# A change to a kernel

A Trainium2 kernel in raw Bass. Each change is traced through the code before it is run; then its result is given, and at the end why.

## The inputs

The reference program's inputs, by name, type and shape:

~~~text
x: float32 [8, 1024, 128]
adj: int32 [8, 1024, 1024]
L0_gnn_W: float32 [128, 128]
L0_gnn_a: float32 [256, 1]
L0_ffn_gamma: float32 [128]
L0_ffn_beta: float32 [128]
L0_ffn_Wr: float32 [128, 8]
L0_ffn_br: float32 [8]
L0_ffn_W1: float32 [8, 128, 256]
L0_ffn_b1: float32 [8, 256]
L0_ffn_W2: float32 [8, 256, 128]
L0_ffn_b2: float32 [8, 128]
L1_gnn_a0: float32 [128]
L1_gnn_a1: float32 [128]
L1_gnn_a2: float32 [128]
L1_gnn_a3: float32 [128]
L1_ffn_Wr: float32 [128, 8]
L1_ffn_br: float32 [8]
L1_ffn_W1: float32 [8, 128, 128]
L1_ffn_b1: float32 [8, 128]
L1_ffn_g1: float32 [8, 128]
L1_ffn_be1: float32 [8, 128]
L1_ffn_m1: float32 [8, 128]
L1_ffn_v1: float32 [8, 128]
L1_ffn_W2: float32 [8, 128, 128]
L1_ffn_b2: float32 [8, 128]
L1_ffn_g2: float32 [8, 128]
L1_ffn_be2: float32 [8, 128]
L1_ffn_m2: float32 [8, 128]
L1_ffn_v2: float32 [8, 128]
L1_ffn_Wo: float32 [8, 128, 128]
L1_ffn_bo: float32 [8, 128]
~~~

## The kernel

This version passes the check below. Parts that the changes do not touch are left out, as marked.

~~~python
from contextlib import ExitStack
from itertools import accumulate
import concourse.bass as bass
from concourse import mybir
F32 = mybir.dt.float32
BF16 = mybir.dt.bfloat16
I32 = mybir.dt.int32
ALU = mybir.AluOpType
ACT = mybir.ActivationFunctionType
AX_X = mybir.AxisListType.X
P = 128
# ... lines 12 to 18 stand in the diff
    def __init__(self):
        self.base, self.n = 0, 0
    def next(self):
        self.n += 1
        return self.base + self.n
    def now(self):
        return self.base + self.n
    def loop(self, turn, per):
        self.start, self.per = self.base + self.n, per
        self.base, self.n = self.start + turn * per, 0
    def end(self, turns):
        assert self.n == self.per, (self.n, self.per)
        self.base, self.n = self.start + turns * self.per, 0
def wait(eng, sem, value):
    if not isinstance(value, int) or value > 0:
        eng.wait_ge(sem, value)
def reached(n, k):
    return not isinstance(n, int) or n >= k
def program(nc, x, adj, p, out):
    B, N, D = x.shape
    NT = N // P
    E = p["L0_ffn_W1"].shape[0]
    HID = p["L0_ffn_W1"].shape[2]
    HC = HID // P
    assert D == P and N == 2 * HALF and HID == 2 * P and E * HID == 2 * N and E * P == N and N == NT * P
    with ExitStack() as whole:
        sems = []
        def sem(name):
            sems.append(name)
            return whole.enter_context(nc.semaphore(name))
        def sb(name, shape, dt=F32, ctx=whole):
            return ctx.enter_context(nc.sbuf_tensor(name, shape, dt))
        X = sb("X", [P, B * N])
        ident = sb("ident", [P, P])
        identb = sb("identb", [P, P], BF16)
        blockI = sb("blockI", [P, P], BF16)
        ones = sb("ones", [P, P], BF16)
        pick = sb("pick", [P, E * P], BF16)
        minus_half = sb("minus_half", [P, B * NT])
        eps_all = sb("eps_all", [P, B * NT])
        half8, eps8 = minus_half[:, 0:NT], eps_all[:, 0:NT]
        order = sb("order", [P, E])
        WIDE = P + 2 + E
        Wg = sb("Wg", [P, WIDE])
        gb = sb("gb", [P, 2])
        W1 = sb("W1", [P, E * HID])
        W2 = sb("W2", [P, E * HC * P])
        Wr0 = sb("Wr0", [P, E])
        br0 = sb("br0", [P, E])
        b20 = sb("b20", [P, E * P])
        V1 = sb("V1", [P, E * P])
        V2 = sb("V2", [P, E * P])
        Vo = sb("Vo", [P, E * P])
        Wr1 = sb("Wr1", [P, E])
        br1 = sb("br1", [P, E])
        bo1 = sb("bo1", [E, P])
        names = ([("L0_ffn_b1", E * HC), ("L0_ffn_gamma", 1), ("L0_ffn_beta", 1)]
                 + [(f"L1_gnn_a{k}", 1) for k in range(4)]
                 + [(f"L1_ffn_{n}", E) for n in ("b1", "g1", "be1", "m1", "v1", "b2", "g2", "be2", "m2", "v2")])
        at, R = {}, 0
        for n, rows in names:
            at[n] = R
            R += rows
        prow = sb("prow", [R, P])
        pcol = sb("pcol", [P, R])
        bn = sb("bn", [P, 4 * E])
        XTN = sb("XTN", [P, B * N])
        flag = sb("flag", [1, 1], I32)
        most = sb("most", [P, B * NT])
        minus1, blocked = sb("minus1", [P, 1]), sb("blocked", [P, 1])
        minusb = sb("minusb", [P, P], BF16)
        kept_x = nc.dram_tensor("kept_x", [B, P, N], F32).ap()
        kept_masks = nc.dram_tensor("masks", [B, P, NT * N], BF16).ap()
        held = sem("held")
        x_loaded, par_loaded = [sem(f"x_loaded{b}") for b in range(4)], sem("par_loaded")
        late_loaded = sem("late_loaded")
        adj_loaded = [sem(f"adj_loaded{i}") for i in range(NT)]
        loads = [(W1[:, :].rearrange("d (e h) -> d e h", e=E), p["L0_ffn_W1"].rearrange("e d h -> d e h")),
                 (W2[:, :].rearrange("h (e c d) -> h e c d", e=E, c=HC),
                  p["L0_ffn_W2"].rearrange("e (c h) d -> h e c d", c=HC)),
# ... lines 99 to 215 left out
        TAKEN, TO_READY, UNTIL_READY = 5, 10, 11
        with ExitStack() as ctx:
# ... lines 218 to 242 left out
            before = tile("before", [P, P], BF16)
# ... lines 244 to 271 left out
            (lg_ps, lg_read, dd_ready, share_ready, ch_ready, rk_ps, rk_read, at_ready, cstep, masks, table_step,
             tail_ready, tails, zero_ready, before_ready) = (sem("b_" + n) for n in (
                 "lg_ps", "lg_read", "dd_ready", "share_ready", "ch_ready", "rk_ps", "rk_read", "at_ready", "const_step",
                 "masks", "table_step", "tail_ready", "tails", "zero_ready",
# ... lines 276 to 320 left out
            def masks_due(eng, b, t):
                if t < BY_VECTOR:
                    eng.wait_ge(nm_ready, b * BY_VECTOR + t + 1)
                else:
                    eng.wait_ge(nma_ready, b * (NT - BY_VECTOR) + t - BY_VECTOR + 1)
            @block.sync
            def _(sp):
# ... lines 328 to 334 left out
                def keep(b):
                    masks_due(sp, b, BY_VECTOR - 1)
# ... lines 337 to 424 left out
                sp.wait_ge(table_step, TAKEN)
                for k in range(NB):
# ... lines 427 to 429 left out
                    if k == RING:
                        sp.wait_ge(table_step, TO_READY)
# ... lines 432 to 446 left out
            def _(pool):
# ... lines 448 to 546 left out
                        pool.wait_ge(half_ready, 1)
                        pool.wait_ge(var_ready, 2)
                        g_.tensor_tensor(var[:, :], var[:, :], half[:, :], ALU.pow).then_inc(half_ready, 1)
                def send_pair(b, k):
                    send(b, (2 * k, 2 * k + 1))
                def gather(b, t):
                    for k in range(2):
                        col = b * 2 * NT + k * NT + t
                        g_.indirect_dma_start((y0, y1)[b][:, k * NT + t, :], None, sorted_y,
                                             bass.IndirectOffsetOnAxis(ap=ROW_I[:, col:col + 1], axis=0)).then_inc(early, 16)
                send_pair(LAST - 1, 0)
                send_pair(LAST - 1, 1)
                root_r(LAST)
                norm_r(LAST)
                for k in range(2, NT):
                    send_pair(LAST - 1, k)
                for k in range(NT):
                    send_pair(LAST, k)
                pool.wait_ge(table_step, UNTIL_READY)
                for q in range(2):
                    stored = pool.value_load(UNTIL[0:1, q:q + 1], min_val=16 * EARLY // 2, max_val=16 * ((NB + 1 - q) // 2))
                    hold(pool, yb_stored[q], stored)
                pool.wait_ge(x0_step, ROWS_STEP)
                for t in range(NT):
                    pool.wait_ge(turned, 18 + t // 2)
                    gather(0, t)
                pool.wait_ge(x0_done, X0_MEANS)
                g_.tensor_tensor(RS0[:, 0, :], MV0[:, :, 1], eps8, ALU.add).then_inc(x0_done, 1)
                pool.wait_ge(x0_done, X0_MEANS + 1)
                g_.tensor_tensor(RS0[:, 1, :], RS0[:, 0, :], half8, ALU.pow).then_inc(x0_done, 1)
                for q in range(2):
                    stored = pool.value_load(UNTIL[0:1, 2 + q:3 + q], min_val=16 * EARLY // 2, max_val=16 * ((NB + 1 - q) // 2))
                    hold(pool, yb_stored[q], stored)
                pool.wait_ge(early, 16 * 2 * NT)
                for t in range(NT):
                    if 40 + t <= NB:
                        pool.wait_ge(turned, 40 + t)
                    if t < NT - 2:
                        gather(1, t)
            @block.tensor
            def _(pe):
                def turn_x(b, h):
                    pe.wait_ge(x_loaded[b % 4], 16 * (b // 4 + 1))
                    if h == 0:
                        if b >= 1:
                            pe.wait_ge(h_ready[2], b)
                        if b >= 3 and not late_rank(b - 1):
                            pe.wait_ge(rk_read, b - 2)
                    elif b >= 1:
                        pe.wait_ge(f1r_ready, b)
                        if b == PCOL + 2:
                            pe.wait_ge(pcol_step, 2)
                    for t in range(4 * h, 4 * h + 4):
                        i = pe.transpose(M[h][:, t % 4 * P:(t % 4 + 1) * P], rows(b, t), ident[:, :])
                    i.then_inc(xnt_ps[h], 1)
                def project(b, k):
                    pe.wait_ge(xnt_ready[k > 0], b + 1)
                    if k == 0:
                        pe.wait_ge(xnt_ready[1], b + 1)
                    elif k == 2:
                        pe.wait_ge(h_ready[0], b + 1)
                    first, end = THIRD[k]
                    for t in range(first, end):
                        i = pe.matmul(MH[k][:, (t - first) * WIDE:(t - first + 1) * WIDE], XNT[:, t * P:(t + 1) * P], Wg[:, :],
                                      start=True, stop=True)
                    i.then_inc(h_ps[k], 1)
                def turn_f1(b):
                    pe.wait_ge(f2_ready, b + 1)
                    if b >= 2:
                        pe.wait_ge(x_added[1], b - 1)
                    pe.transpose(F1T[0:3 * NT, 0:P], F3[:, :, :].rearrange("p j t -> p (j t)"), identb[:, :]).then_inc(f1t_ps, 1)
                def turn_el(b, h):
                    pe.wait_ge(el_ready, 2 * b + h + 1)
                    if h == 0 and b + 2 < B:
                        pe.wait_ge(h_ready[2], b + 3)
                    elif h == 0:
                        pe.wait_ge(rk_read, b)
                    elif b + 2 < B:
                        pe.wait_ge(h_ready[1], b + 3)
                        if late_rank(b + 1):
                            pe.wait_ge(rk_read, b)
                    elif b == LAST:
                        pe.wait_ge(x_added[1], b)
                    for t in range(4 * h, 4 * h + 4):
                        i = pe.transpose(M[h][:, t % 4 * P:(t % 4 + 1) * P], EL[:, t * P:(t + 1) * P], ident[:, :])
                    i.then_inc(elt_ps[h], 1)
                def route(b, tiles):
                    pe.wait_ge(x_added[0], b + 1)
                    for t in tiles:
                        i = pe.matmul(M[0][:, t * E:(t + 1) * E], EL[:, t * P:(t + 1) * P], Wg[:, P + 2:WIDE], start=True, stop=True)
                    if tiles[-1] == NT - 1:
                        i.then_inc(lg_ps, 1)
                def rank(b):
                    pe.wait_ge(before_ready, 1)
                    pe.wait_ge(ch_ready, b + 1)
                    if late_rank(b + 2):
                        pe.wait_ge(h_ready[1], b + 4)
                    RK = ranks_of(b)
                    pe.matmul(RK[:, 0:(NT + 1) * E], before[:, :], CH[:, :, :], start=True, stop=False)
                    for t in range(NT):
                        later = NT - t
                        i = pe.matmul(RK[:, (t + 1) * E:(NT + 1) * E].rearrange("p (l e) -> p l e", e=E), ones[:, :],
                                      CH[:, t:t + 1, :].to_broadcast([P, later, E]), start=False, stop=(t == NT - 1))
                    i.then_inc(rk_ps, 1)
                def logits(g):
                    b, c = g // NT, g % NT
                    if c == 0:
                        pe.wait_ge(f1r_ready, b + 1)
                    if g >= 2:
                        pe.wait_ge(y_ready, g - 1)
                    t = T[g % 2]
                    for h in range(2):
                        for r in range(4 * h, 4 * h + 4):
                            if c == 0:
                                masks_due(pe, b, r)
                            pe.matmul(t[:, r * P:(r + 1) * P], NM[:, b % 2, r, c * P:(c + 1) * P],
                                      minusb[:, :], start=(r % 4 == 0), stop=False)
                            i = pe.matmul(t[:, r * P:(r + 1) * P], pick[:, r * P:(r + 1) * P], F1R[:, b % 2, :],
                                          start=False, stop=(r % 4 == 3))
                    i.then_inc(t_ready, 1)
                def attend(g, halves=(0, 1)):
                    b, c = g // NT, g % NT
                    pe.wait_ge(hs_ready, g + 1)
                    for h in halves:
                        if c == 0:
                            if b >= 1:
                                pe.wait_ge(el_ready, 2 * b - 1 + h)
                            pe.matmul(O[:, h * HALF:(h + 1) * HALF], ones[:, :], one_row[:, :], start=True, stop=False)
                        pe.matmul(O[:, h * HALF:(h + 1) * HALF], HS[:, g % 3, :], Y[:, g % 4, h * HALF:(h + 1) * HALF],
                                  start=False, stop=(c == NT - 1)).then_inc(pv_done, 1)
                pe.wait_ge(g_ready, 2)
                pe.matmul(T[0][:, 0:WIDE], EL[:, 0:P], Wg[:, :], start=True, stop=True)
                pe.matmul(T[0][:, WIDE:WIDE + E], EL[:, P:2 * P], Wr0[:, :], start=True, stop=True).then_inc(g_ps, 1)
                for h in range(2):
                    turn_x(0, h)
                pe.wait_ge(g_ready, 3)
                for k in range(3):
                    project(0, k)
                turn_f1(0)
                for g in range(G):
                    b, c = g // NT, g % NT
                    logits(g)
                    if c == 1 and b < LAST:
                        for h in range(2):
                            turn_x(b + 1, h)
                    if c == 2 and b < LAST:
                        for k in range(2):
                            project(b + 1, k)
                    if c == 3 and b < LAST:
                        project(b + 1, 2)
                    if c == 3 and late_rank(b):
                        rank(b - 2)
                    if c == 4 and b >= 1:
                        for h in range(2):
                            turn_el(b - 1, h)
                    if c == 5 and b >= 1:
                        route(b - 1, range(0, 4))
                    if c == 6 and b < LAST:
                        turn_f1(b + 1)
                    if c == 7 and b == PCOL:
                        pe.wait_ge(f1r_ready, PCOL + 2)
                        pe.wait_ge(par_loaded, 16 * len(loads))
                        pe.transpose(M[1][:, 0:R], prow[:, :], ident[0:R, 0:R]).then_inc(pcol_step, 1)
                    if g >= 3:
                        attend(g - 3)
                    if c == 0 and b >= LAST - 1:
                        rank(b - 2)
                    if b == LAST and c == 1:
                        pe.wait_ge(table_step, 1)
                        pe.matmul(M[1][:, 0:1], before[:, :], ubf[:, 0:1], start=True, stop=True).then_inc(table_step, 1)
                    if b == LAST and c == 2:
                        pe.wait_ge(table_step, 3)
                        pe.matmul(M[0][0:1, 0:EARLY], rel[:, :], hot[:, 0:EARLY], start=True, stop=True)
                        pe.matmul(M[0][0:1, EARLY:2 * EARLY], ef[:, :], hot[:, 0:EARLY], start=True, stop=True
                                  ).then_inc(table_step, 1)
# ... lines 722 to 755 left out
                def turn_x0(h):
                    pe.wait_ge(x0_done, X0_NORM)
                    pe.wait_ge(table_step, TO_READY)
# ... lines 759 to 761 left out
                def rank_blocks():
                    pe.wait_ge(table_step, TAKEN + 1)
                    pe.matmul(TB[:, E:E + 2], before[:, :], ubf[:, :], start=True, stop=True)
                    pe.matmul(TB[:, 0:E], ones[:, :], below[:, :], start=True, stop=True).then_inc(table_step, 1)
                def list_blocks():
                    pe.wait_ge(table_step, TAKEN + 3)
# ... lines 768 to 775 left out
                    pe.matmul(TC[0:1, 5 * NB + 2:5 * NB + 4], both[:, :], within[:, :], start=True, stop=True
                              ).then_inc(table_step, 1)
# ... lines 778 to 791 left out
                        route(LAST, range(NT))
                    if k == 3:
                        rank(LAST)
                    if k == 4:
                        rank_blocks()
                    if k == 5:
                        list_blocks()
                    if k in (TURN, TURN + 1):
                        turn_x0(k - TURN)
                result(NB - 1)
            @block.scalar
            def _(act):
                def copy_xnt(b, h):
                    act.wait_ge(xnt_ps[h], b + 1)
                    if b >= 1:
                        act.wait_ge(h_ps[2], b)
                    nc.scalar.copy(XNT[:, h * HALF:(h + 1) * HALF], M[h][:, :]).then_inc(xnt_ready[h], 1)
                def copy_h(b, k):
                    act.wait_ge(h_ps[k], b + 1)
                    if b >= 2:
                        act.wait_ge(hs_ready, (b - 1) * NT)
                        act.wait_ge(xg_ready, b - 1)
                    first, end = THIRD[k]
                    nc.scalar.copy(H[:, b % 2, first:end, :].rearrange("p t d -> p (t d)"), MH[k][:, 0:(end - first) * WIDE]
                                   ).then_inc(h_ready[k], 1)
                def relu(g):
                    b, c = g // NT, g % NT
                    act.wait_ge(t_ready, g + 1)
                    if c == 0:
                        act.wait_ge(f2_ready, b + 1)
                    if g >= 2:
                        act.wait_ge(y_ready, g - 1)
                    nc.scalar.activation(R4[:, g % 2, :], T[g % 2][:, :], ACT.Relu, bias=F2[:, b % 2, c:c + 1],
                                         scale=4.0).then_inc(r4_ready, 1)
                def prob(g):
                    act.wait_ge(y_ready, g + 1)
                    if g >= 4:
                        act.wait_ge(hs_ready, g - 3)
                    nc.scalar.activation(Y[:, g % 4, :], Y[:, g % 4, :], ACT.Exp, bias=NMX[:, g % 4:g % 4 + 1], scale=-1.0,
                                         accum_out=Z[:, g % 4:g % 4 + 1]).then_inc(pr_ready, 1)
                def convert(b, t):
                    act.wait_ge(adj_loaded[t], 16 * (b + 1))
                    if t == BY_VECTOR and b >= 2:
                        act.wait_ge(t_ready, (b - 1) * NT)
                        act.wait_ge(kept, 16 * (b - 1))
                    nc.scalar.activation(NM[:, b % 2, t, :], ADJ[:, t, :], ACT.Relu, bias=blocked[:, :], scale=BLOCKED
                                         ).then_inc(nma_ready, 1)
                def grown(b):
                    if b >= 1:
                        act.wait_ge(lg_ps, b)
                    for h in range(2):
                        act.wait_ge(pv_done, 2 * (b + 1) * NT - 1 + h)
                        nc.scalar.activation(EL[:, h * HALF:(h + 1) * HALF], O[:, h * HALF:(h + 1) * HALF], ACT.Exp,
                                             bias=minus1[:, :]).then_inc(ex_ready, 1)
                def weight(b):
                    act.wait_ge(dd_ready, 2 * b + 1)
                    if b >= 1:
                        act.wait_ge(share_ready, b)
                    nc.scalar.activation(ex[:, :], dd[:, :], ACT.Exp).then_inc(dd_ready, 1)
                expert = {}
                def first_weights(k):
                    if k == 0:
                        act.wait_ge(table_step, TAKEN)
                        act.wait_ge(kept, 16 * B)
                        act.wait_ge(par_loaded, 16 * len(loads))
                        act.wait_ge(pcol_step, 2)
                    if k >= 2:
                        act.wait_ge(ge_ready, 2 * k - 2)
                    expert[k] = act.value_load(EXPERT[0:1, k:k + 1], min_val=0, max_val=E - 1)
                    nc.scalar.copy(B1E[:, k % 2, :], pcol[:, bass.ds(expert[k] * HC + at["L0_ffn_b1"], HC)])
                    nc.scalar.copy(W1E[:, k % 2, :], W1[:, bass.ds(expert[k] * HID, HID)]).then_inc(w1_ready, 1)
                def second_weights(k):
                    if k >= 2:
                        act.wait_ge(out_ready, k - 1)
                    nc.scalar.copy(W2E[:, k % 2, :], W2[:, bass.ds(expert[k] * HC * P, HC * P)]).then_inc(w2_ready, 1)
                for h in range(2):
                    copy_xnt(0, h)
                for k in range(3):
                    copy_h(0, k)
                for t in range(BY_VECTOR, NT):
# ... lines 872 to 879 stand in the diff
                    if c == 0 and b >= 2:
                        weight(b - 2)
                    if c == 1 and b < LAST:
                        for h in range(2):
                            copy_xnt(b + 1, h)
# ... lines 885 to 894 stand in the diff
                    if b == LAST and c == 6:
                        second_weights(0)
                def tail_row(e):
                    act.wait_ge(tail_ready, 1)
                    row = act.value_load(tail[0:1, e:e + 1], min_val=e * SEATS, max_val=e * SEATS + B * N)
                    nc.scalar.dma_start(sorted_x[bass.ds(row, BLOCK), :].rearrange("(p t) d -> p t d", p=P),
                                        zero[:, :].rearrange("p (t d) -> p t d", d=P)).then_inc(tail_rows, 16)
                def keep_x(b):
                    for h in range(2):
                        act.wait_ge(x_added[h], b + 1)
                    nc.scalar.dma_start(kept_x[b, :, :], X[:, b * N:(b + 1) * N]).then_inc(kept, 16)
                def copy_bx(k):
                    act.wait_ge(turned, k + 1)
                    n = tiles_of(k) * P
                    nc.scalar.activation(XT[:, k % 2, 0:n], bN[k % 2][:, 0:n], ACT.Identity,
                                         bias=pcol[:, at["L0_ffn_beta"]:at["L0_ffn_beta"] + 1],
                                         scale=pcol[:, at["L0_ffn_gamma"]:at["L0_ffn_gamma"] + 1]).then_inc(xt_ready, 1)
                def gelu(k, c):
                    act.wait_ge(u_ready, 2 * k + c + 1)
                    if c == 0 and k >= 2:
                        act.wait_ge(out_ready, k - 1)
                    n = tiles_of(k) * P
                    nc.scalar.activation(GE[:, k % 2, c, 0:n], bU[c][:, 0:n], ACT.Gelu, bias=B1E[:, k % 2, c:c + 1]).then_inc(ge_ready, 1)
                def copy_x0(h):
                    act.wait_ge(x0_done, X0_TURNED)
                    nc.scalar.copy(x0t[:, h * HALF:(h + 1) * HALF], XP[h][:, :]).then_inc(x0_done, 1)
                prob(G - 1)
                copy_bx(0)
                grown(LAST)
                weight(LAST - 1)
                act.wait_ge(zero_ready, 1)
                for k in range(NB):
                    for c in range(HC):
                        gelu(k, c)
                    if k + 1 < NB:
                        copy_bx(k + 1)
                    if k + 2 < OTHERS:
                        first_weights(k + 2)
                    if k + 1 < OTHERS:
                        second_weights(k + 1)
                    if RING - 1 <= k < RING - 1 + E // 2:
                        tail_row(E // 2 + k - (RING - 1))
                    if k == TURN + 2:
                        for h in range(2):
                            copy_x0(h)
                    if k in (RING + E, RING + E + 2):
                        keep_x(LAST - 1 + (k - RING - E) // 2)
                    if k == JOIN + NT + 1:
                        act.wait_ge(x0_done, X0_MEANS)
                        keep_x(0)
                weight(LAST)
            @block.vector
            def _(dve):
                step = Count()
                v = nc.vector
                def op(f, *a, **k):
                    f(*a, **k).then_inc(dstep, 1)
                    dve.wait_ge(dstep, step.next())
                def wide(t):
                    return t.unsqueeze(2).to_broadcast([P, NT, E])
                def convert(b, t):
                    dve.wait_ge(adj_loaded[t], 16 * (b + 1))
                    if t == 0 and b >= 2:
                        dve.wait_ge(t_ready, (b - 1) * NT)
                        dve.wait_ge(kept, 16 * (b - 1))
                    v.tensor_scalar(NM[:, b % 2, t, :], ADJ[:, t, :], 0.0, -BLOCKED, ALU.is_le,
                                    ALU.mult).then_inc(nm_ready, 1)
                def moments(b):
                    for t in range(NT):
                        i = v.bn_stats(ST[:, t, :], rows(b, t))
                    i.then_inc(dstep, 1)
                    dve.wait_ge(dstep, step.next())
                    for t in range(NT):
                        i = v.bn_aggr(MV[:, t, :], ST[:, t, :])
                    i.then_inc(dstep, 1)
                    dve.wait_ge(dstep, step.next())
                def stats(b):
                    moments(b)
                    if b >= 2:
                        dve.wait_ge(inv_ready, b - 1)
# ... lines 975 to 1019 left out
                def elu(b):
                    for h in range(2):
                        dve.wait_ge(ex_ready, 2 * b + h + 1)
                        el = EL[:, h * HALF:(h + 1) * HALF]
                        v.scalar_tensor_tensor(out=el, in0=el, scalar=1.0, in1=O[:, h * HALF:(h + 1) * HALF], op0=ALU.min,
                                               op1=ALU.max).then_inc(el_ready, 1)
# ... lines 1026 to 1089 left out
                def full_blocks():
# ... lines 1091 to 1094 left out
                    v.tensor_copy(ubf[:, 0:1], full[:, :]).then_inc(table_step, 1)
                def take_full():
                    dve.wait_ge(table_step, 2)
                    op(v.tensor_copy, got[:, :], M[1][:, 0:1])
                    v.tensor_scalar(hot[:, 0:EARLY], kth[:, 0:EARLY], got[:, :], full[:, :], ALU.is_equal, ALU.mult
                                    ).then_inc(table_step, 1)
                def list_full():
                    dve.wait_ge(table_step, TAKEN - 1)
                    v.tensor_reduce(taken[:, :], hot[:, 0:EARLY], AX_X, ALU.add)
                    v.tensor_scalar(FROM[:, 0:EARLY], M[0][0:1, 0:EARLY], float(SPARE), None, ALU.add)
                    v.tensor_copy(EXPERT[:, 0:EARLY], M[0][0:1, EARLY:2 * EARLY]).then_inc(table_step, 1)
                TB, TC = M[0][:, 0:2 + E], M[1][:, 0:5 * NB + 4]
                def used_blocks():
# ... lines 1108 to 1116 left out
                    op(v.tensor_tensor, used[:, :], used2[:, 0:1], used2[:, 1:2], ALU.add)
                    op(v.scalar_tensor_tensor, out=filled[:, 1:2], in0=taken[:, :], scalar=-2.0, in1=used[:, :],
                       op0=ALU.mult, op1=ALU.add)
                    v.tensor_copy(ubf[:, :], filled[:, :])
                    v.tensor_scalar(below[:, :], upto[:, :], used[:, :], None, ALU.mult).then_inc(table_step, 1)
                def take_rest():
                    dve.wait_ge(table_step, TAKEN + 2)
                    op(v.tensor_copy, places[:, :], TB[:, E:E + 2])
                    op(v.tensor_scalar, hot[:, EARLY:WHOLES], kth[:, 0:WHOLES - EARLY], places[:, 0:1], filled[:, 0:1], ALU.is_equal,
                       ALU.mult)
                    op(v.tensor_reduce, later[:, :], hot[:, EARLY:WHOLES], AX_X, ALU.add)
                    op(v.tensor_scalar, rest[:, :], used2[:, :], taken[:, :], later[:, :], ALU.subtract, ALU.subtract)
                    op(v.tensor_tensor, both[:, :], rest[:, 0:1], rest[:, 1:2], ALU.add)
                    op(v.tensor_scalar, places[:, 0:1], places[:, 0:1], float(WHOLES - EARLY), -2.0, ALU.min, ALU.mult)
                    op(v.tensor_tensor, got[:, :], places[:, 0:1], places[:, 1:2], ALU.add)
                    op(v.tensor_tensor, pick8[:, :], mine[:, :], TB[:, 0:E], ALU.mult)
                    op(v.tensor_reduce, dest[:, :], pick8[:, :], AX_X, ALU.add)
                    op(v.scalar_tensor_tensor, out=dest[:, :], in0=dest[:, :], scalar=float(PART), in1=jrow[:, :],
                       op0=ALU.mult, op1=ALU.add)
                    op(v.tensor_scalar, hot[:, WHOLES:NB], kth[:, 0:NR], got[:, :], rest[:, 0:1], ALU.is_equal, ALU.mult)
                    op(v.tensor_tensor, got[:, :], got[:, :], rest[:, 0:1], ALU.add)
                    op(v.tensor_scalar, hot2[:, :], kth[:, 0:NR], got[:, :], rest[:, 1:2], ALU.is_equal, ALU.mult)
                    v.tensor_tensor(hot[:, WHOLES:NB], hot[:, WHOLES:NB], hot2[:, :], ALU.add).then_inc(table_step, 1)
                    op(v.tensor_scalar, pick8[:, :], TB[:, 0:E], float(PART), -float(SPARE), ALU.mult, ALU.add)
                    v.scalar_tensor_tensor(out=shift8[:, :], in0=order[:, :], scalar=float(SEATS), in1=pick8[:, :],
                                           op0=ALU.mult, op1=ALU.add)
                def list_rest():
                    dve.wait_ge(table_step, TAKEN + 4)
                    op(v.scalar_tensor_tensor, out=kspare[:, :], in0=TC[0:1, 4 * NB:5 * NB], scalar=1.0, in1=koff[:, :],
                       op0=ALU.add, op1=ALU.mult)
                    v.tensor_scalar(FROM[:, EARLY:NB], TC[0:1, EARLY:NB], float(SPARE), None, ALU.add)
                    v.tensor_scalar(NEED[:, EARLY:NB], TC[0:1, 3 * NB + EARLY:4 * NB], -float(SENT_ALL - SENT_LOW),
                                    float(SENT_ALL), ALU.mult, ALU.add)
                    v.tensor_copy(EXPERT[:, EARLY:NB], TC[0:1, NB + EARLY:2 * NB])
                    v.tensor_tensor(TO[:, :], TC[0:1, 2 * NB:3 * NB], kspare[:, :], ALU.add).then_inc(table_step, 1)
                    op(v.tensor_copy, least[:, :], TC[0:1, 5 * NB:5 * NB + 4])
                    op(v.tensor_tensor, upto_k[:, :], least[:, 2:4], least[:, 0:2], ALU.subtract)
                    op(v.tensor_scalar, upto_k[:, :], upto_k[:, :], float(WHOLES - EARLY), None, ALU.add)
                    op(v.tensor_scalar, least[:, 2:4], least[:, 2:4], 1.0, None, ALU.min)
                    op(v.tensor_tensor, upto_k[:, :], upto_k[:, :], least[:, 2:4], ALU.mult)
                    op(v.tensor_tensor, upto_k[:, :], upto_k[:, :], least[:, 0:2], ALU.add)
                    op(v.tensor_scalar, upto_k[:, :], upto_k[:, :], float(EARLY), None, ALU.add)
                def list_stores():
                    for b in range(2):
                        op(v.tensor_scalar, stored_by[:, b, 0:NB], kth[0:1, :], upto_k[:, b:b + 1], 16.0, ALU.is_lt, ALU.mult)
                    op(v.tensor_reduce, until[:, :, :], stored_by[:, :, :].rearrange("p b (k q) -> p b q k", q=2), AX_X, ALU.add)
                    v.tensor_copy(UNTIL[:, :], until[:, :, :].rearrange("p b q -> p (b q)")).then_inc(table_step, 1)
                def col(n):
                    return pcol[:, at[f"L1_ffn_{n}"]:at[f"L1_ffn_{n}"] + E]
                def variances():
                    dve.wait_ge(pcol_step, 1)
                    v.tensor_copy(pcol[:, :], M[1][:, 0:R]).then_inc(pcol_step, 1)
                    dve.wait_ge(pcol_step, 2)
                    for k in range(2):
                        v.tensor_scalar(var[:, k * E:(k + 1) * E], col(f"v{k + 1}"), BN_EPS, None, ALU.add).then_inc(var_ready, 1)
                def batch_norms():
                    dve.wait_ge(half_ready, 2)
                    for k in range(2):
                        u, w = diff[:, k * E:(k + 1) * E], prod[:, k * E:(k + 1) * E]
                        s, t = bn[:, 2 * k * E:(2 * k + 1) * E], bn[:, (2 * k + 1) * E:(2 * k + 2) * E]
                        op(v.tensor_tensor, u, col(f"b{k + 1}"), col(f"m{k + 1}"), ALU.subtract)
                        op(v.tensor_tensor, s, col(f"g{k + 1}"), var[:, k * E:(k + 1) * E], ALU.mult)
                        op(v.tensor_tensor, w, u, s, ALU.mult)
                        v.tensor_tensor(t, w, col(f"be{k + 1}"), ALU.add)
                dve.wait_ge(g_ready, 1)
                v.tensor_scalar(EL[:, P:2 * P], EL[:, 0:P], gb[:, 1:2], float(P), ALU.mult, ALU.mult).then_inc(g_ready, 1)
                dve.wait_ge(g_ps, 1)
                v.tensor_tensor(Wg[:, :], Wg[:, :], T[0][:, 0:WIDE], ALU.subtract)
                v.tensor_tensor(br0[:, :], br0[:, :], T[0][:, WIDE:WIDE + E], ALU.add).then_inc(g_ready, 1)
                dve.wait_ge(x_loaded[0], 16)
                stats(0)
                op(v.memset, F1R[:, :, :], 0.0)
                v.memset(one_row[:, :], 1.0 / P)
                for e in range(E):
                    v.memset(NEXT[:, e:e + 1], float(e * SEATS))
                v.memset(CH[:, :, :], 0.0)
                v.memset(stored_by[:, :, :], 0.0)
                for t in range(BY_VECTOR):
                    convert(0, t)
                parts(0)
# ... lines 1197 to 1207 stand in the diff
                            full_blocks()
                    if c == 0 and b == 0:
                        dve.wait_ge(x_loaded[1], 16)
                        stats(1)
                    if c == STATS and b + 2 < B:
                        dve.wait_ge(x_loaded[(b + 2) % 4], 16 * ((b + 2) // 4 + 1))
                        stats(b + 2)
                    if b == LAST and c == 1:
                        take_full()
                    if b == LAST and c == 2:
# ... lines 1218 to 1224 stand in the diff
                    if c == 5 and b >= 1:
                        stats_r(b - 1)
# ... lines 1227 to 1233 stand in the diff
                    if c == 7 and 1 <= b < LAST:
                        choose_second(b - 1)
                    if c == 7 and b == PCOL:
                        variances()
                    if c == 7 and b == PCOL + 1:
                        batch_norms()
                share(G - 1)
                choose_second(LAST - 1)
                seat(LAST - 1)
                elu(LAST)
                add(LAST)
                stats_r(LAST)
                shares(LAST - 1)
                x0_at = Count()
                x0_joined_at, x0_stats_at = {}, {}
                def expert(k):
                    return dve.value_load(EXPERT[0:1, k:k + 1], min_val=0, max_val=E - 1)
                def first_weights(k, e):
                    dve.wait_ge(ge_ready, 2 * k - 2)
                    if k == OTHERS:
                        dve.wait_ge(w1_ready, OTHERS)
                    v.tensor_copy(B1E[:, k % 2, :], pcol[:, bass.ds(e * HC + at["L0_ffn_b1"], HC)])
                    v.tensor_copy(W1E[:, k % 2, :], W1[:, bass.ds(e * HID, HID)]).then_inc(w1_ready, 1)
                def second_weights(k, e):
                    if k == OTHERS:
                        dve.wait_ge(w2_ready, OTHERS)
                    v.tensor_copy(W2E[:, k % 2, :], W2[:, bass.ds(e * HC * P, HC * P)]).then_inc(w2_ready, 1)
                def finish(k, e):
                    dve.wait_ge(out_ready, k + 1)
                    if k == 0:
                        dve.wait_ge(kept, 16 * B)
                        dve.wait_ge(par_loaded, 16 * len(loads))
                    if k >= RING:
                        dve.wait_ge(yb_stored[k % 2], 16 * ((k - RING) // 2 + 1))
                    tiles = tiles_of(k)
                    v.tensor_tensor(YB[:, k % RING, 0:tiles, :], bY[k % 2][:, 0:tiles * P].rearrange("p (t d) -> p t d", d=P),
                                    b20[:, bass.ds(e * P, P)].unsqueeze(1).to_broadcast([P, tiles, P]), ALU.add
                                    ).then_inc(yb_ready, 1)
                def result_rows(e):
                    v.tensor_scalar(TMP[:, :], CHOSEN[:, :], float(E - e), shift8[:, e:e + 1], ALU.is_equal, ALU.mult
                                    ).then_inc(x0_step, 1)
                    dve.wait_ge(x0_step, x0_at.next())
                    v.tensor_tensor(ROW[:, :], ROW[:, :], TMP[:, :], ALU.add).then_inc(x0_step, 1)
                    dve.wait_ge(x0_step, x0_at.next())
                    if e == E - 1:
                        v.tensor_copy(ROW_I[:, :], ROW[:, :]).then_inc(x0_step, 1)
                        assert x0_at.next() == ROWS_STEP
                def rows0(t):
                    return X[:, t * P:(t + 1) * P]
                def join(t):
                    for k in range(2):
                        if k == 1:
                            dve.wait_ge(x0_step, x0_joined_at[t])
                        v.scalar_tensor_tensor(out=rows0(t), in0=y0[:, k * NT + t, :], scalar=SHARE[:, k * NT + t:k * NT + t + 1],
                                               in1=rows0(t), op0=ALU.mult, op1=ALU.add).then_inc(x0_step, 1)
                        x0_joined_at[t] = x0_at.next()
                def stats0(t):
                    dve.wait_ge(x0_step, x0_joined_at[t])
                    v.bn_stats(ST0[:, t, :], rows0(t)).then_inc(x0_step, 1)
                    x0_stats_at[t] = x0_at.next()
                def mean0(t):
                    dve.wait_ge(x0_step, x0_stats_at[t])
                    i = v.bn_aggr(MV0[:, t, :], ST0[:, t, :])
                    if t == NT - 1:
                        i.then_inc(x0_done, 1)
                def norm0(h):
                    dve.wait_ge(x0_done, X0_ROOT)
                    for t in range(4 * h, 4 * h + 4):
                        i = v.tensor_scalar(FT[:, t * P:(t + 1) * P], rows0(t), MV0[:, t, 0:1], RS0[:, 1, t:t + 1],
                                            ALU.subtract, ALU.mult)
                    i.then_inc(x0_done, 1)
                def weigh(h):
                    dve.wait_ge(x0_done, X0_READ)
                    v.tensor_scalar(x0ta[:, h * HALF:(h + 1) * HALF], x0t[:, h * HALF:(h + 1) * HALF], a0, None, ALU.mult)
                dve.wait_ge(table_step, TAKEN)
                e, coming, last = expert(0), None, None
                for k in range(NB):
                    if k < WHOLES - 1:
                        done, e = e, expert(k + 1)
                    else:
# ... lines 1314 to 1336 left out
                    if k == EARLY - 2:
                        dve.wait_ge(table_step, TO_READY)
# ... lines 1339 to 2416 left out
~~~

## The check

Each version is built for the chip and then run in the instruction-level simulator with its race detector on. The run must end, and the outputs must be finite and agree with the reference within bounds. A version can fail by a data race, a semaphore race, a deadlock, NaN or inf, wrong values, a read of memory that it has not written, or a refusal by the build. The simulator fills memory that was never written with NaN and refuses most reads of bytes that still belong to an earlier tile. The race detector takes semaphore waits and drains, with what follows from them, as order. Queue order serves between TensorE's matmuls and transposes, except in the row-tile case below; on another engine it does not order a compute instruction's write after an earlier compute instruction's read, whatever the distance. It also counts as data races, when nothing orders them, two engines on one PSUM bank and 32-partition quadrant, reads included; two matmuls from different row tiles of one tiling mode into one bank and quadrant; and two Pool instructions in which different Q7 cores both read or both write the same 16 partitions, the cores being counted from each operand's start partition. A wait on an engine's compute instruction covers its earlier compute instructions. Most reads of SBUF or PSUM bytes last written under another tensor's name are refused, padding included.

## Change 1, to the kernel above

~~~diff
--- before.py
+++ after.py
@@ -12,7 +12,7 @@
 HALF = 512
 SLOPE = 0.2
 BLOCKED = -float(2 ** 55)
-BY_VECTOR = 4
+BY_VECTOR = 3
 EPS = 1e-5
 BN_EPS = 1e-3
 class Count:
@@ -872,8 +872,6 @@
                     convert(0, t)
                 for g in range(G):
                     b, c = g // NT, g % NT
-                    if c == 3 and b >= 1:
-                        grown(b - 1)
                     relu(g)
                     if g >= 1:
                         prob(g - 1)
@@ -885,10 +883,12 @@
                     if c == 2 and b < LAST:
                         for k in range(2):
                             copy_h(b + 1, k)
+                    if c == 2 and b >= 1:
+                        grown(b - 1)
                     if c == 3 and b < LAST:
                         copy_h(b + 1, 2)
                     if b < LAST:
-                        for t in (((), (), (), (), (4,), (5,), (6,), (7,)) if b == 0 else ((4,), (), (), (), (5,), (6,), (7,), ()))[c]:
+                        for t in (((), (), (), (3,), (4,), (5,), (6, 7), ()) if b == 0 else ((3, 4), (), (), (), (5,), (6,), (7,), ()))[c]:
                             convert(b + 1, t)
                     if b == LAST and c in (4, 5):
                         first_weights(c - 4)
@@ -1197,11 +1197,11 @@
                 copy_f1(0)
                 for g in range(G):
                     b, c = g // NT, g % NT
-                    if c == 3 and b >= 1:
-                        elu(b - 1)
                     shift(g)
                     if g >= 1:
                         share(g - 1)
+                    if c == 2 and b >= 1:
+                        elu(b - 1)
                     if c == (3 if late_rank(b) else 0) and b >= 2:
                         seat(b - 2)
                         if b == LAST:
@@ -1218,7 +1218,7 @@
                         list_full()
                     if c == 3 and b == 0:
                         block_rows()
-                    if c == 2 and b >= 2:
+                    if c == 3 and b >= 2:
                         shares(b - 2)
                     if c == 4 and b >= 1:
                         add(b - 1)
@@ -1227,7 +1227,7 @@
                     if c == 6 and b < LAST:
                         copy_f1(b + 1)
                     if b < LAST:
-                        for t in (((), (), (), (0, 1), (2, 3), (), (), ()) if b == 0 else ((0, 1), (), (2, 3), (), (), (), (), ()))[c]:
+                        for t in (((), (), (), (0, 1), (2,), (), (), ()) if b == 0 else ((0, 1), (), (2,), (), (), (), (), ()))[c]:
                             convert(b + 1, t)
                     if c == 6 and b >= 1:
                         choose_first(b - 1)
~~~

### Trace

1. The hunks, in order.
   - `BY_VECTOR` goes 4 → 3: mask tile 3 moves from Vector to ACT. Touches NM, ADJ, nm_ready, nma_ready.
   - ACT: `grown(b - 1)` leaves the head of c == 3.
   - ACT: `grown(b - 1)` enters c == 2 after `copy_h`. The convert table gains tile 3; for b == 0, tiles 6 and 7 share c == 6.
   - Vector: `elu(b - 1)` moves from the head of c == 3 to c == 2 after `share(g - 1)`. Touches EL, O, el_ready.
   - Vector: `shares(b - 2)` moves c == 2 → 3.
   - Vector: the convert table drops tile 3.

2. Does every mask tile get converted once, in counter order? ACT for b == 0 gives 3, 4, 5, 6, 7. For b ≥ 1 it gives (3, 4), 5, 6, 7. Vector gives (0, 1), 2 in both cases. Initial loops: `range(BY_VECTOR)` is 0..2 and `range(BY_VECTOR, NT)` is 3..7. `masks_due` for b=1, t=3 asks nma_ready 1·5+0+1 = 6, the first increment after block 0's five. For b=1, t=2 it asks nm_ready 6, the third of block 1. Counts agree through the last block.

3. Is NM tile 3 overwritten too early? ACT's guard is `if t == BY_VECTOR and b >= 2`, so it now fires at tile 3, the first in ACT order. convert(2, 3), at block 1 c=0, waits t_ready 8 and kept 16: block 0's logits and mask store are done. Tiles 4..7 follow on the same queue after those waits. Vector's guard stays on tile 0. Closed.

4. Can ACT stall on adj_loaded[3]? convert(b+1, 3) sits before convert(b+1, 4), which already stood at c=0 for b ≥ 1. The block-b contents of ADJ tile 3 were converted one block earlier, so its slot can be refilled. The SP reload lines are left out; the printed `keep` uses `BY_VECTOR - 1`, giving tile 2, the last Vector tile.

5. Is the ACT mask value the same and legal? The form is the one tiles 4..7 use: Relu with scale BLOCKED into bf16 SBUF. Nothing new in operand kind.

6. Does the new `grown` deadlock? In block b, c=2, PE issues logits, project(b+1, 0), project(b+1, 1), then attend(8b−1). That attend raises pv_done to 16b. `grown(b-1)` waits 16b−1 and 16b. Project needs xnt_ready from ACT c=1; attend needs hs_ready 8b, from share(8b−1) at Vector c=0 and its follow-up. ACT executes relu, prob and both `copy_h` first. Between the old and new places no ACT instruction stands, as its c=2 convert entry is empty. ACT's order there is unchanged.

7. Does the earlier `elu` block anything ACT or PE needs? It waits ex_ready 2b−1 and 2b. Before it Vector has issued shift(g) and share(g−1), for which ACT already issued relu(g) and prob(g−1). Later at c=2 come list_full in LAST, and convert 2. list_full needs table_step 4, which PE raises after attend at c=2, so neither holds the other. PE's next attend, at c=3, waits el_ready 2b−1+h, now met sooner.

8. PSUM banks of O: ACT reads half h after its pv_done. Elu reads half h after ex_ready for that half, while ACT may read the other bank. PE reopens bank h only after el_ready, which follows both reads. The Trainium skill's PSUM page makes two engines on one bank and quadrant an error; these waits keep them apart.

9. EL: `grown(b-1)` waits lg_ps b−1, the previous route's last matmul. turn_el stays at c=4 behind el_ready; `add` stays at c=4. No earlier reader is uncovered.

10. `shares(b-2)` at c=3: ACT's weight(b−2) ran at c=0. The next weight(b−1), block b+1 c=0, waits share_ready b−1, which shares reaches at c=3 of block b. choose_first and choose_second follow at c=6 and c=7. With late_rank, seat(b−2) now precedes shares; the tail also has seat(LAST−1) before shares(LAST−1). Their bodies are left out, so overlap of scratch between seat and shares is not visible.

11. Late rank: rank(b−2) at PE c=3 waits h_ready[1] b+2, raised by copy_h(b+1, 1) ahead of `grown`. Seat at Vector c=3 then finds rk_ps. No cycle.

12. Weighing: no printed line yields a fault. The riskiest access is ACT's write of NM tile 3, closed by `if t == BY_VECTOR and b >= 2` with its two waits. Residual risk lies in the omitted SP, seat and shares bodies. The forecast is a pass.

Verdict before the run: it passes the check (chance of passing: 84 in 100).

### Result

The version failed with a data race.

~~~text
PsumBankConflict: PSUM bank conflict (core 0): PE WRITE(M0) and the earlier DVE READ(M0) both use PSUM bank 6, partitions 0-31, and nothing orders them: the earlier instruction is DVE instruction #749 and engine PE is only synchronized with DVE instructions through #746.
Prior Instruction I-8404 : DVE TensorCopy out=[dt.int32@EXPERT_set:[[46, 1], [1, 12]]] in=[dt.float32@M0_set+12:[[512, 1], [1, 12]]]  update:S[b_table_step]++1
Current Instruction I-4697 :  PE Matmult wait:S[b_rk_read]>=6 out=[dt.float32@M0_set:[[512, 128], [1, 128]]] in=[dt.float32@ident_set:[[128, 128], [1, 128]], dt.float32@Vo_set:[[1024, 128], [1, 128]]] start_tensor_calc=True stop_tensor_calc=True is_transpose=True tile_size=(128, 128) tile_position=(0, 0) 
~~~

## Trying a fix

PE's transpose in `turn_el(6, 0)`, block `LAST`, c == 4, writes M0 (bank 6). Vector's #749 is the last copy of `list_full()`, which reads `M[0][0:1, EARLY:2 * EARLY]`. The branch waits only `rk_read` 6, besides `el_ready` 13. Before the change, `elu(6)` followed `list_full()` on Vector, so `el_ready` also covered that read. Moving `elu(b - 1)` to c == 2 puts it ahead: #746 is likely its second half, reached through `attend(56)`, and `list_full()` issues #747 to #749. `y_ready` 59 covers only `shift(58)`, also earlier. M1's reader, `take_full()` at c == 1, still precedes `elu`. The repair must order `turn_el` after `list_full()`. Its own increment brings `table_step` to `TAKEN`, so a PE wait there keeps the earlier `elu` and does not lean on Vector's order.

~~~diff
--- before.py
+++ after.py
@@ -622,4 +622,5 @@
                     elif h == 0:
                         pe.wait_ge(rk_read, b)
+                        pe.wait_ge(table_step, TAKEN)
                     elif b + 2 < B:
                         pe.wait_ge(h_ready[1], b + 3)
~~~

Count 5 of `table_step` is the increment on #749, so the M0 write follows both PSUM reads. PE raises count 4 at c == 2, before it waits at c == 4, and Vector needs nothing later from PE to reach `list_full()`, so no cycle arises. For `turn_el(LAST, 0)` the wait is already met. The remaining risk is another cover lost by the moved `elu` or `shares`, in the left-out bodies; a pass is the likelier outcome. Chance of passing: 82 in 100.

The patched version passed the check.

The run confirms that the wait in `turn_el` closes the reported conflict and that the build and the rest of the check hold; the patched version was not run on a chip. It cures the fault. It keeps the earlier `elu` and makes that transpose, with what PE issues after it, wait for `list_full()`. The wait still leans on Vector's order in one respect: the increment is on #749, and the other read of `M[0]`, the `tensor_scalar` into `FROM`, is covered because it stands before #749 on Vector. For `turn_el(LAST, 0)` the wait is redundant. Placing `elu(b - 1)` after `list_full()` inside c == 2 is another place to mend; that version was not run.

## Why change 1 failed

The deciding rule is the check's: a wait on an engine's compute instruction covers that instruction and the earlier compute instructions on its engine, and nothing issued after it. Queue order on Vector protected the copy while `elu` stood behind it.

The result on a chip could be harmed. The PSUM page of the Trainium skill makes a TensorE write at the same time as a VectorE read on one bank and quadrant a hardware error, and the read mostly gets wrong data, and an early transpose would also overwrite the table being read. Whether timing brings them together was not run.

The trace in hindsight. The forecast was wrong. Step 7 named both the moved `elu` and the `list_full` that it jumps over, but asked only whether either blocks the other, then noted that the `el_ready` wait is "now met sooner". It did not ask what that wait stopped covering. Step 9 then closed with "No earlier reader is uncovered" after considering EL alone. Listing the readers of `M[0]` in block LAST, against `turn_el`'s two waits for b = 6 and h = 0, would have shown the gap.

Step 12 ranked the NM tile 3 write as the riskiest access, although that one is closed. Its statements that no printed line yields a fault and that residual risk lies in the omitted bodies are false: `turn_el`, `list_full` and the move of `elu` are all printed.

To carry over. When an instruction carrying a semaphore increment moves earlier on its queue, list every instruction it jumps over and check whether a waiter on that semaphore relied on them being covered, in every buffer that is read or written after the wait, PSUM banks included.
